# A change to a kernel

A Trainium2 kernel in Tile for eight cores. Each change is traced through the code before it is run; then its result is given, and at the end why.

## The inputs

From the reference program:

~~~python
kernel_name = 'mk_xattn_ffn_d2_seqx_r8_b34d01'
~~~

The reference program's inputs, by name, type and shape, before any split over the cores:

~~~text
x: bfloat16 [2, 512, 128]
ctx_1024: bfloat16 [2, 77, 128]
L0_xattn_conv_w: bfloat16 [4, 128, 128]
L0_xattn_conv_b: bfloat16 [128]
L0_ffn_router_w: bfloat16 [8, 128]
L0_ffn_router_b: bfloat16 [8]
L0_ffn_W: bfloat16 [8, 128, 256]
L0_ffn_V: bfloat16 [8, 128, 256]
L0_ffn_W_out: bfloat16 [8, 256, 128]
L1_xattn_Wq: bfloat16 [128, 128]
L1_xattn_bq: bfloat16 [128]
L1_xattn_Wk: bfloat16 [128, 128]
L1_xattn_bk: bfloat16 [128]
L1_xattn_Wv: bfloat16 [128, 128]
L1_xattn_bv: bfloat16 [128]
L1_xattn_Wo: bfloat16 [128, 128]
L1_xattn_bo: bfloat16 [128]
L1_ffn_router_w: bfloat16 [160, 128]
L1_ffn_expert_bias: bfloat16 [160]
L1_ffn_w_gate: bfloat16 [160, 64, 128]
L1_ffn_w_down: bfloat16 [160, 128, 64]
L1_ffn_w_gate_shared: bfloat16 [64, 128]
L1_ffn_w_down_shared: bfloat16 [128, 64]
~~~

## The kernel

This version passes the check below.

~~~python
import numpy as np
import concourse.bass as bass
from concourse import mybir
F32 = mybir.dt.float32
BF = mybir.dt.bfloat16
OP = mybir.AluOpType
ACT = mybir.ActivationFunctionType
AX = mybir.AxisListType
GROUPS = [list(range(8))]
def input_shard_spec():
    e = ("core_a", "core_b", "hbm")
    return {
        "x": ("core_a", None, None),
        "ctx_1024": ("core_a", None, None),
        "L1_ffn_w_gate": (e, None, None),
        "L1_ffn_w_down": (e, None, None),
    }
def _tables():
    p = np.arange(128)
    a = np.zeros((128, 216), np.float32)
    a[:, 4:132] = np.eye(128)
    b = np.zeros((128, 336), np.float32)
    b[:, 0:128] = p[:, None] < p[None, :]
    b[:, 128:132] = (p[:, None] // 8) % 4 == np.arange(4)[None, :]
    for r in range(8):
        for s in range(8):
            b[:, 144 + r * 24 + s] = s // 4 == r // 4
            b[:, 144 + r * 24 + 8 + s] = s // 4 < r // 4
            b[:, 144 + r * 24 + 16 + s] = (s // 4 == r // 4) and s % 4 < r % 4
    for q in range(4):
        for m in range(5):
            a[:, 196 + q * 5 + m] = m > 0 or q > 0
    import ml_dtypes
    return np.eye(128, dtype=np.float32), a.astype(ml_dtypes.bfloat16), b.astype(ml_dtypes.bfloat16)
def kernel(tc, ins, outs):
    nc = tc.nc
    out = outs[0]
    f_np, a_np, b_np = _tables()
    f_d = nc.inline_tensor(f_np, name="tab_f")
    a_d = nc.inline_tensor(a_np, name="tab_a")
    b_d = nc.inline_tensor(b_np, name="tab_b")
    V, S, G, T = nc.vector, nc.scalar, nc.gpsimd, nc.tensor
    with tc.sbuf_pool(name="w", bufs=1) as wp, tc.sbuf_pool(name="s", bufs=2) as sp, \
         tc.psum_pool(name="ps", bufs=6) as pp, tc.psum_pool(name="pacc", bufs=1) as pa:
        def W(shape, dt, name):
            return wp.tile(shape, dt, name=name)
        def PS(shape, dt=F32, name="ps"):
            return pp.tile(shape, dt, tag="ps", name=name)
        u_d = tc.dram_tile([96, 128], BF, name="u_d")
        selall = W([128, 8, 8], BF, "selall")
        wtg = W([128, 8, 1280], BF, "wtg")
        wta = W([128, 8, 512], BF, "wta")
        wtb = W([128, 8, 768], BF, "wtb")
        fin = [W([64, 8, 128], BF, "fin%d" % i) for i in range(2)]
        with tc.collective(replica_groups=GROUPS, shared_outs=[selall[:], wtg[:], wta[:], wtb[:], fin[0][:], fin[1][:]], sems=6) as cc, \
             tc.manual_schedule():
            s_cnt, s_wg, s_wd, s_we, *s_fin = cc.sems
            x = ins["x"][:, :, :].rearrange("b s d -> (b s) d")
            ctx_d = ins["ctx_1024"][:, :, :].rearrange("b s d -> (b s) d")
            own = W([128, 4, 128], BF, "own")
            x80 = W([80, 128], BF, "x80")
            tb = W([128, 216], BF, "tb")
            tb2 = W([128, 336], BF, "tb2")
            idf = W([128, 128], F32, "idf")
            ctx = W([77, 128], BF, "ctx")
            convw = W([128, 4, 128], BF, "convw")
            rows = W([1, 936], BF, "rows")
            r0w = W([8, 128], BF, "r0w")
            V0 = W([128, 8, 256], BF, "V0")
            W0 = W([128, 8, 256], BF, "W0")
            WO0 = W([128, 8, 2, 128], BF, "WO0")
            wgn = W([128, 10, 128], BF, "wgn")
            wdn = W([128, 1280], BF, "wdn")
            wn = W([128, 4, 128], BF, "wn")
            r1w = W([80, 2, 128], BF, "r1w")
            wgs = W([64, 128], BF, "wgs")
            wds = W([128, 64], BF, "wds")
            RB = {"L0_xattn_conv_b": (0, 128), "L0_ffn_router_b": (128, 8), "L1_xattn_bq": (136, 128), "L1_xattn_bk": (264, 128),
                  "L1_xattn_bv": (392, 128), "L1_xattn_bo": (520, 128), "L1_ffn_expert_bias": (648, 160)}
            def row(k):
                o, n = RB[k]
                return rows[:, o:o + n]
            def load_row(eng, k):
                eng.dma_start(out=row(k), in_=ins[k][:].unsqueeze(0))
            nc.sync.dma_start(out=own[:], in_=x.rearrange("(p j) d -> p j d", j=4))
            S.dma_start(out=tb[:], in_=a_d[:, :])
            nc.sync.dma_start(out=x80[:], in_=x[252:332, :])
            S.dma_start(out=ctx[:], in_=ctx_d)
            S.preload_act_table(ACT.Silu)
            load_row(G, "L0_xattn_conv_b")
            load_row(G, "L0_ffn_router_b")
            G.dma_start(out=r0w[:], in_=ins["L0_ffn_router_w"][:, :])
            nc.sync.dma_start(out=convw[:], in_=ins["L0_xattn_conv_w"][:, :, :].rearrange("k i o -> i k o"))
            wg_rows = ins["L1_ffn_w_gate"][:, :, :].rearrange("e i h -> (e i) h")
            nc.sync.dma_start(out=wgn[:, 0:8, :], in_=wg_rows[0:1024, :].rearrange("(s p c) h -> p s c h", s=2, c=4))
            nc.sync.dma_start(out=idf[:], in_=f_d[:, :])
            nc.sync.dma_start(out=wgn[:, 8:10, :], in_=wg_rows[1024:1280, :].rearrange("(p c) h -> p c h", c=2))
            def load_l0(h):
                sl = slice(4 * h, 4 * h + 4)
                nc.sync.dma_start(out=V0[:, sl, :], in_=ins["L0_ffn_V"][sl, :, :].rearrange("e d f -> d e f"))
                nc.sync.dma_start(out=W0[:, sl, :], in_=ins["L0_ffn_W"][sl, :, :].rearrange("e d f -> d e f"))
            load_l0(0)
            load_l0(1)
            nc.sync.dma_start(out=r1w[:], in_=ins["L1_ffn_router_w"][:, :].rearrange("(c p) h -> p c h", p=80))
            nc.sync.dma_start(out=wgs[:], in_=ins["L1_ffn_w_gate_shared"][:, :])
            nc.sync.dma_start(out=wds[:], in_=ins["L1_ffn_w_down_shared"][:, :])
            for h in range(2):
                sl = slice(4 * h, 4 * h + 4)
                nc.sync.dma_start(out=WO0[:, sl, :, :], in_=ins["L0_ffn_W_out"][sl, :, :].rearrange("e (p c) d -> p e c d", c=2))
            nc.sync.dma_start(out=tb2[:], in_=b_d[:, :])
            for i, k in enumerate(("Wk", "Wv", "Wq", "Wo")):
                nc.sync.dma_start(out=wn[:, i, :], in_=ins["L1_xattn_" + k][:, :])
            idb = tb[:, 4:132]
            tri = tb2[:, 0:128]
            m4 = tb2[:, 128:132]
            wide = W([128, 512], BF, "wide")
            V.memset(wide[:], 1.0)
            onesb = wide[:, 0:128]
            one1 = wide[0:1, 0:128]
            mhalf = W([128, 1], F32, "mhalf")
            V.memset(mhalf[:], -0.5)
            lncT = W([128, 4, 128], BF, "lncT")
            V.memset(lncT[:], 0.0)
            crow = W([1, 128], BF, "crow")
            V.memset(crow[:], 0.0)
            V.memset(crow[:, 60:64], 1.0)
            sB = W([128, 128], BF, "sB")
            V.memset(sB[:], 0.0)
            sC = W([77, 128], BF, "sC")
            V.memset(sC[:], 0.0)
            va = W([77, 16, 9], BF, "va")
            V.memset(va[:], 1.0)
            pidv = V.partition_id()
            qv = V.snap(pidv % 4)
            s2 = V.snap(qv // 3 + 87)
            pidt = T.partition_id()
            qt = T.snap(pidt % 4)
            j1 = T.snap((qt + 3) % 4)
            s1 = T.snap((qt + 3) // 4 + 8)
            j2 = T.snap((qt + 1) % 4)
            def keep_warm(n, dst):
                for _ in range(n):
                    T.matmul(dst, lhsT=onesb, rhs=wide[:], start=True, stop=True)
            def warm(n):
                if n:
                    keep_warm(n, PS([128, 512], F32, "wm")[:])
            dum = pa.tile([128, 512], F32, name="dum", tag="py1")
            def stats(src, name, n=128):
                st = wp.tile([128, 6], F32, name=name + "_st")
                mv = wp.tile([128, 2], F32, name=name + "_mv")
                V.bn_stats(out=st[0:n, :], in_=src)
                V.bn_aggr(out=mv[0:n, :], in_=st[0:n, :])
                r = wp.tile([128, 1], F32, name=name + "_r")
                v = wp.tile([128, 1], F32, name=name + "_v")
                V.tensor_scalar(out=v[0:n, :], in0=mv[0:n, 1:2], scalar1=1e-5, scalar2=None, op0=OP.add)
                G.tensor_tensor(out=r[0:n, :], in0=v[0:n, :], in1=mhalf[0:n, :], op=OP.pow)
                return mv, r
            V.tensor_copy(sB[:, 64:128], tb[:, bass.ds(s2, 64)])
            psrc = PS([128, 128], F32, "psrc")
            T.matmul(psrc[:], lhsT=tb[0:64, bass.ds(s1, 128)], rhs=own[0:64, bass.ds(j1, 1), :].rearrange("p a d -> p (a d)"), start=True, stop=False)
            T.matmul(psrc[:], lhsT=sB[:], rhs=own[:, bass.ds(j2, 1), :].rearrange("p a d -> p (a d)"), start=False, stop=True)
            mvc, rc = stats(x80[:], "lc", 80)
            V.tensor_copy(sC[:, 108:128], tb[0:77, 1:81].rearrange("s (m q) -> s q m", q=4)[:, bass.ds(qv, 1), :].rearrange("s a m -> s (a m)"))
            V.tensor_copy(crow[:, 59:60], tb[0:1, bass.ds(qv * 5 + 196, 1)])
            mvs = W([128, 2], F32, "ls_mv")
            st_s = W([128, 6], F32, "ls_st")
            V.bn_stats(out=st_s[:], in_=psrc[:])
            V.bn_aggr(out=mvs[:], in_=st_s[:])
            pcomp = PS([128, 128], F32, "pcomp")
            T.matmul(pcomp[:], lhsT=idb, rhs=own[:, bass.ds(qt, 1), :].rearrange("p a d -> p (a d)"), start=True, stop=False)
            T.matmul(pcomp[:], lhsT=sC[:], rhs=ctx[:], start=False, stop=False)
            T.matmul(pcomp[:], lhsT=crow[:], rhs=row("L0_xattn_conv_b"), start=False, stop=False)
            lnc = W([80, 128], BF, "lnc")
            V.tensor_scalar(out=lnc[:], in0=x80[:], scalar1=mvc[0:80, 0:1], scalar2=rc[0:80, :], op0=OP.subtract, op1=OP.mult)
            pt = PS([128, 80], BF, "pt")
            T.transpose(pt[:], lnc[:], idb[0:80, 0:80])
            rs = W([128, 1], F32, "ls_r")
            vs = W([128, 1], F32, "ls_v")
            V.tensor_scalar(out=vs[:], in0=mvs[:, 1:2], scalar1=1e-5, scalar2=None, op0=OP.add)
            G.tensor_tensor(out=rs[:], in0=vs[:], in1=mhalf[:], op=OP.pow)
            xc = W([128, 128], F32, "xc")
            V.tensor_scalar(out=xc[:], in0=psrc[:], scalar1=mvs[:, 0:1], scalar2=None, op0=OP.subtract)
            V.tensor_tensor(out=lncT[:, :, 59:64],
                            in0=pt[:].rearrange("i (m q k) -> i q k m", q=4, k=4)[:, bass.ds(qv, 1), :, :].rearrange("i a k m -> i (a k) m"),
                            in1=tb[:, bass.ds(qv * 5 + 196, 5)].unsqueeze(1).to_broadcast([128, 4, 5]), op=OP.mult)
            for k in ("L1_xattn_bk", "L1_xattn_bv", "L1_xattn_bq", "L1_xattn_bo"):
                load_row(G, k)
            for k in range(4):
                T.matmul(pcomp[:], lhsT=lncT[:, k, :], rhs=convw[:, k, :], start=False, stop=(k == 3))
            x1 = W([128, 128], F32, "x1")
            V.scalar_tensor_tensor(out=x1[:], in0=xc[:], scalar=rs[:], in1=pcomp[:], op0=OP.mult, op1=OP.add)
            pr = PS([128, 8], BF, "pr")
            T.transpose(pr[:], r0w[:], idb[0:8, 0:8])
            r0T = W([128, 8], F32, "r0T")
            S.copy(r0T[:], pr[:])
            mine = W([128, 2, 10, 128], BF, "mine")
            def flip(m, g, eng):
                ptw = PS([128, 5, 128], BF, "ptw")
                for j in range(5):
                    b = 5 * g + j
                    if m == 0:
                        src = wgn[:, b, :]
                    elif b < 8:
                        src = wdn[:, (b // 4) * 512:(b // 4 + 1) * 512].rearrange("h (p c) -> h c p", c=4)[:, b % 4, :]
                    else:
                        src = wdn[:, 1024:1280].rearrange("h (p c) -> h c p", c=2)[:, b - 8, :]
                    T.transpose(ptw[:, j, :], src, idb)
                if eng is S:
                    S.copy(mine[:, m, 5 * g:5 * g + 5, :], ptw[:])
                else:
                    V.tensor_copy(mine[:, m, 5 * g:5 * g + 5, :], ptw[:])
            flip(0, 0, S)
            flip(0, 1, S)
            mv1, rs1 = stats(x1[:], "n1")
            load_row(G, "L1_ffn_expert_bias")
            xb1 = W([128, 128], BF, "xb1")
            V.tensor_scalar(out=xb1[:], in0=x1[:], scalar1=mv1[:, 0:1], scalar2=rs1[:], op0=OP.subtract, op1=OP.mult)
            xn1 = W([128, 128], F32, "xn1")
            V.tensor_scalar(out=xn1[:], in0=x1[:], scalar1=mv1[:, 0:1], scalar2=rs1[:], op0=OP.subtract, op1=OP.mult)
            keep_warm(3, dum[:])
            pTb1 = PS([128, 128], BF, "pTb1")
            T.transpose(pTb1[:], xb1[:], idb)
            t1b = W([128, 128], BF, "t1b")
            S.copy(t1b[:], pTb1[:])
            pT1 = PS([128, 128], F32, "pT1")
            T.transpose(pT1[:], xn1[:], idf[:])
            t1f = W([128, 128], F32, "t1f")
            V.tensor_copy(t1f[:], pT1[:])
            py = [pa.tile([128, 4, 128], F32, name="py%d" % i) for i in range(2)]
            plg = PS([128, 8], F32, "plg")
            T.matmul(plg[:], lhsT=one1, rhs=row("L0_ffn_router_b"), start=True, stop=False)
            pvs, pws_, hhs = {}, {}, {}
            def l0_v(g):
                pv = PS([128, 4, 128], F32, "pv")
                for j in range(4):
                    e, c = 2 * g + j // 2, j % 2
                    T.matmul(pv[:, j, :], lhsT=V0[:, e, c::2], rhs=t1b[:], start=True, stop=True)
                sv = sp.tile([128, 4, 128], BF, tag="sv", name="sv", bufs=4)
                S.activation(out=sv[:], in_=pv[:], func=ACT.Silu)
                pvs[g] = sv
            def l0_w(g):
                pw = PS([128, 4, 128], F32, "pw")
                for j in range(4):
                    e, c = 2 * g + j // 2, j % 2
                    T.matmul(pw[:, j, :], lhsT=W0[:, e, c::2], rhs=t1b[:], start=True, stop=True)
                pws_[g] = pw
            def l0_mul(g):
                hh = sp.tile([128, 4, 128], BF, tag="hh", name="hh", bufs=4)
                V.tensor_tensor(out=hh[:], in0=pvs[g][:], in1=pws_[g][:], op=OP.mult)
                hhs[g] = hh
            def l0_down(g):
                for j in range(2):
                    e = 2 * g + j
                    for c in range(2):
                        T.matmul(py[e // 4][:, e % 4, :], lhsT=hhs[g][:, 2 * j + c, :], rhs=WO0[:, e, c, :], start=(c == 0), stop=(c == 1))
            l0_v(0)
            l0_v(1)
            T.matmul(plg[:], lhsT=t1f[:], rhs=r0T[:], start=False, stop=True)
            mx = W([128, 8], F32, "mx")
            V.max(out=mx[:], in_=plg[:])
            sel = W([128, 8], BF, "sel")
            V.tensor_scalar(out=sel[:], in0=plg[:], scalar1=mx[:, 1:2], scalar2=None, op0=OP.is_ge)
            cc.remote_dma_broadcast_einops(selall[:], sel[:], remote_sem=s_cnt, repeat="R p f -> S p R f")
            V.memset(wdn[0:1, 0:1], 0.0)
            nc.sync.dma_start(out=wdn[:].rearrange("h (e i) -> h e i", i=64), in_=ins["L1_ffn_w_down"][:, :, :].rearrange("e h i -> h e i"))
            hs = W([128, 1], F32, "hs")
            G.tensor_scalar(out=hs[:], in0=mx[:, 0:1], scalar1=mx[:, 1:2], scalar2=-0.5, op0=OP.add, op1=OP.mult)
            th = W([128, 8], F32, "th")
            l0_w(0)
            l0_v(2)
            S.activation(out=th[:], in_=plg[:], func=ACT.Tanh, bias=hs[:], scale=1.0)
            l0_w(1)
            l0_w(2)
            l0_mul(0)
            l0_mul(1)
            l0_v(3)
            l0_w(3)
            pw0 = W([128, 8], F32, "pw0")
            G.tensor_scalar(out=pw0[:], in0=th[:], scalar1=0.5, scalar2=0.5, op0=OP.mult, op1=OP.add)
            l0_mul(2)
            gj = W([1, 1], BF, "gj")
            G.tensor_copy(gj[:], hhs[1][0:1, 0, 0:1])
            cc.remote_dma_broadcast_einops(wtg[:], mine[:, 0, :, :].rearrange("p a b -> p (a b)"), remote_sem=s_wg, repeat="R p f -> S p R f")
            pws = W([128, 8], F32, "pws")
            G.tensor_tensor(out=pws[:], in0=pw0[:], in1=sel[:], op=OP.mult)
            l0_down(0)
            l0_down(1)
            cc.wait_inc(s_cnt, 16, acquire=[selall[:]])
            sm3 = W([128, 3, 8, 8], BF, "sm3")
            V.tensor_tensor(out=sm3[:], in0=selall[:].unsqueeze(1).to_broadcast([128, 3, 8, 8]),
                            in1=tb2[:, bass.ds(pidv * 24 + 144, 24)].rearrange("p (k r) -> p k r", k=3).unsqueeze(3).to_broadcast([128, 3, 8, 8]), op=OP.mult)
            wT = W([128, 4, 128], BF, "wT")
            ptq = PS([128, 4, 128], BF, "ptq")
            for i in range(4):
                T.transpose(ptq[:, i, :], wn[:, i, :], idb)
            pct = PS([128, 77], BF, "pct")
            T.transpose(pct[:], ctx[:], idb[0:77, 0:77])
            ctxT = W([128, 77], BF, "ctxT")
            S.copy(wT[:], ptq[:])
            S.copy(ctxT[:], pct[:])
            warm(1)
            ppre = PS([128, 64], F32, "ppre")
            for k, l in enumerate((tri, onesb, idb)):
                T.matmul(ppre[:], lhsT=l, rhs=sm3[:, k, :, :].rearrange("p r e -> p (r e)"), start=(k == 0), stop=(k == 2))
            l0_mul(3)
            l0_down(2)
            pre = W([128, 8], F32, "pre")
            V.tensor_reduce(out=pre[:], in_=ppre[:].rearrange("p (r e) -> p e r", r=8), axis=AX.X, op=OP.add)
            w0 = W([128, 8], F32, "w0")
            V.scalar_tensor_tensor(out=w0[:], in0=pre[:], scalar=256.0, in1=pws[:], op0=OP.is_lt, op1=OP.mult)
            l0_down(3)
            pk = PS([128, 77], F32, "pk")
            T.matmul(pk[:], lhsT=wT[:, 0, :], rhs=ctxT[:], start=True, stop=False)
            T.matmul(pk[:], lhsT=row("L1_xattn_bk"), rhs=onesb[0:1, 0:77], start=False, stop=True)
            pvv = PS([77, 128], F32, "pvv")
            T.matmul(pvv[:], lhsT=ctxT[:], rhs=wT[:, 1, :], start=True, stop=False)
            T.matmul(pvv[:], lhsT=onesb[0:1, 0:77], rhs=row("L1_xattn_bv"), start=False, stop=True)
            sacc = W([128, 8, 128], BF, "sacc")
            psum4 = PS([128, 128], F32, "psum4")
            V.tensor_tensor(out=sacc[:, 4:8, :], in0=py[1][:], in1=w0[:, 4:8].unsqueeze(2).to_broadcast([128, 4, 128]), op=OP.mult)
            for e in range(4):
                S.mul(sacc[:, e, :], py[0][:, e, :], w0[:, e:e + 1])
            for i, e in enumerate((0, 1, 4, 5, 6, 7, 2, 3)):
                T.matmul(psum4[:], lhsT=idb, rhs=sacc[:, e, :], start=(i == 0), stop=(i == 7))
            warm(3)
            kT = W([128, 77], BF, "kT")
            S.mul(kT[:], pk[:], 8.0 ** -0.5)
            S.copy(va[:, :, 0:8], pvv[:].rearrange("p (h d) -> p h d", d=8))
            S.preload_act_table(ACT.Exp)
            x2 = W([128, 128], F32, "x2")
            V.tensor_tensor(out=x2[:], in0=x1[:], in1=psum4[:], op=OP.add)
            mv2, rs2 = stats(x2[:], "n2")
            kbd = W([128, 4, 77], BF, "kbd")
            G.tensor_tensor(out=kbd[:], in0=kT[:].unsqueeze(1).to_broadcast([128, 4, 77]),
                            in1=m4.unsqueeze(2).to_broadcast([128, 4, 77]), op=OP.mult)
            r1T = W([128, 160], F32, "r1T")
            pr1 = PS([128, 160], BF, "pr1")
            for c in range(2):
                T.transpose(pr1[:, 80 * c:80 * c + 80], r1w[:, c, :], idb[0:80, 0:80])
            rbp = W([1, 160], BF, "rbp")
            eb = row("L1_ffn_expert_bias")
            for src, dst, cp in ((pr1[:], r1T, S.copy), (eb, rbp, G.tensor_copy)):
                v = src.rearrange("p (r x) -> p r x", x=20)
                cp(dst[:, 0:64].rearrange("p (r x) -> p r x", x=8), v[:, :, 0:8])
                cp(dst[:, 64:160].rearrange("p (x r) -> p x r", r=8), src.rearrange("p (r x) -> p x r", x=20)[:, 8:20, :])
            psh = PS([128, 2, 128], BF, "psh")
            T.transpose(psh[:, 0, 0:64], wgs[:], idb[0:64, 0:64])
            T.transpose(psh[0:64, 1, :], wds[:], idb)
            wgsT = W([128, 64], BF, "wgsT")
            wdsT = W([64, 128], BF, "wdsT")
            S.copy(wgsT[:], psh[:, 0, 0:64])
            S.copy(wdsT[:], psh[0:64, 1, :])
            flip(1, 0, S)
            flip(1, 1, S)
            dum2 = pa.tile([128, 512], F32, name="dum2", tag="py1")
            cc.remote_dma_broadcast_einops(wta[:], mine[:, 1, 0:4, :].rearrange("p a b -> p (a b)"), remote_sem=s_wd, repeat="R p f -> S p R f")
            cc.remote_dma_broadcast_einops(wtb[:], mine[:, 1, 4:10, :].rearrange("p a b -> p (a b)"), remote_sem=s_we, repeat="R p f -> S p R f")
            xn2 = W([128, 128], BF, "xn2")
            V.tensor_scalar(out=xn2[:], in0=x2[:], scalar1=mv2[:, 0:1], scalar2=rs2[:], op0=OP.subtract, op1=OP.mult)
            keep_warm(4, dum2[:])
            pT2 = PS([128, 128], BF, "pT2")
            T.transpose(pT2[:], xn2[:], idb)
            t2b = W([128, 128], BF, "t2b")
            V.tensor_copy(t2b[:], pT2[:])
            pq = PS([128, 128], F32, "pq")
            T.matmul(pq[:], lhsT=row("L1_xattn_bq"), rhs=one1, start=True, stop=False)
            T.matmul(pq[:], lhsT=wT[:, 2, :], rhs=t2b[:], start=False, stop=True)
            qT = W([128, 128], BF, "qT")
            V.tensor_copy(qT[:], pq[:])
            nmb = W([128, 16], BF, "nmb")
            pavs = pa.tile([128, 16, 9], F32, name="pavs", tag="py0")
            psts = {}
            def att_s(g):
                psx = PS([128, 4, 77], F32, "psx")
                T.matmul(psx[:], lhsT=qT[32 * g:32 * g + 32, :], rhs=kbd[32 * g:32 * g + 32, :, :], start=True, stop=True)
                V.tensor_reduce(out=nmb[:, 4 * g:4 * g + 4], in_=psx[:], axis=AX.X, op=OP.max, negate=True)
            def att_t(g):
                pst = PS([77, 4, 128], F32, "pst")
                psts[g] = pst
                for j in range(4):
                    T.matmul(pst[:, j, :], lhsT=kbd[32 * g:32 * g + 32, j, :], rhs=qT[32 * g:32 * g + 32, :], start=(j == 0), stop=False, skip_group_check=True)
            def att_m(g):
                for j in range(4):
                    h = 4 * g + j
                    T.matmul(psts[g][:, j, :], lhsT=nmb[:, h:h + 1].to_broadcast([128, 77]), rhs=idb, start=False, stop=(j == 3), skip_group_check=True)
            def att_e(g):
                pe = sp.tile([77, 4, 128], BF, tag="pe", name="pe", bufs=4)
                S.activation(out=pe[:], in_=psts[g][:], func=ACT.Exp)
                for j in range(4):
                    T.matmul(pavs[:, 4 * g + j, :], lhsT=pe[:, j, :], rhs=va[:, 4 * g + j, :], start=True, stop=True)
            selm = W([64, 8, 128], BF, "selm")
            G.tensor_copy(selm[:].rearrange("p r (e i) -> p (r e) i", i=16), idb[0:64, 0:64].unsqueeze(2).to_broadcast([64, 64, 16]))
            keep_warm(1, dum2[:])
            for g in range(4):
                att_s(g)
            att_t(0)
            att_t(1)
            keep_warm(2, dum2[:])
            att_m(0)
            att_t(2)
            att_m(1)
            att_t(3)
            att_m(2)
            att_m(3)
            keep_warm(1, dum2[:])
            for g in range(4):
                att_e(g)
            keep_warm(3, dum2[:])
            S.preload_act_table(ACT.Silu)
            rec = W([128, 16], F32, "rec")
            V.reciprocal(rec[:], pavs[:, :, 8])
            att = W([128, 16, 8], BF, "att")
            V.tensor_tensor(out=att[:], in0=pavs[:, :, 0:8], in1=rec[:].unsqueeze(2).to_broadcast([128, 16, 8]), op=OP.mult)
            paT = PS([128, 128], BF, "paT")
            T.transpose(paT[:], att[:].rearrange("p h d -> p (h d)"), idb)
            aT = W([128, 128], BF, "aT")
            V.tensor_copy(aT[:], paT[:])
            pao = PS([128, 128], F32, "pao")
            T.matmul(pao[:], lhsT=one1, rhs=row("L1_xattn_bo"), start=True, stop=False)
            T.matmul(pao[:], lhsT=aT[:], rhs=wT[:, 3, :], start=False, stop=True)
            x3 = W([128, 128], F32, "x3")
            V.tensor_tensor(out=x3[:], in0=x2[:], in1=pao[:], op=OP.add)
            mv3, rs3 = stats(x3[:], "n3")
            xb3 = W([128, 128], BF, "xb3")
            V.tensor_scalar(out=xb3[:], in0=x3[:], scalar1=mv3[:, 0:1], scalar2=rs3[:], op0=OP.subtract, op1=OP.mult)
            xn3 = W([128, 128], F32, "xn3")
            V.tensor_scalar(out=xn3[:], in0=x3[:], scalar1=mv3[:, 0:1], scalar2=rs3[:], op0=OP.subtract, op1=OP.mult)
            keep_warm(5, dum2[:])
            pTb3 = PS([128, 128], BF, "pTb3")
            T.transpose(pTb3[:], xb3[:], idb)
            t3b = W([128, 128], BF, "t3b")
            S.copy(t3b[:], pTb3[:])
            pT3 = PS([128, 128], F32, "pT3")
            T.transpose(pT3[:], xn3[:], idf[:])
            t3f = W([128, 128], F32, "t3f")
            V.tensor_copy(t3f[:], pT3[:])
            cc.wait_inc(s_wg, 16, acquire=[wtg[:]])
            groups = [[(r, 512 * s + 128 * c) for c in range(4)] for s in range(2) for r in range(8)]
            groups += [[(r, 1024 + 128 * c) for r in (2 * i, 2 * i + 1) for c in range(2)] for i in range(4)]
            sgs, hws = {}, {}
            def gate(g):
                pg = PS([128, 4, 128], F32, "pg")
                for j, (r, o) in enumerate(groups[g]):
                    T.matmul(pg[:, j, :], lhsT=wtg[:, r, o:o + 128], rhs=t3b[:], start=True, stop=True)
                sg = W([128, 4, 128], BF, "sg%d" % g)
                S.activation(out=sg[:], in_=pg[:], func=ACT.Silu)
                sgs[g] = sg
            def down(g):
                for j, (r, o) in enumerate(groups[g]):
                    T.matmul(pyr[:], lhsT=hws[g][:, j, :], rhs=wta[:, r, o:o + 128] if o < 512 else wtb[:, r, o - 512:o - 384],
                             start=(g == 0 and j == 0), stop=(g == 19 and j == 3))
            def mul(g, eng):
                hw = W([128, 4, 128], BF, "hw%d" % g)
                if g < 16:
                    eng.tensor_tensor(out=hw[:], in0=sgs[g][:], in1=cB[:, g, :].unsqueeze(1).to_broadcast([128, 4, 128]), op=OP.mult)
                else:
                    o = 16 + 2 * (g - 16)
                    eng.tensor_tensor(out=hw[:].rearrange("p (a c) t -> p a c t", a=2), in0=sgs[g][:].rearrange("p (a c) t -> p a c t", a=2),
                                      in1=cB[:, o:o + 2, :].unsqueeze(2).to_broadcast([128, 2, 2, 128]), op=OP.mult)
                hws[g] = hw
            pyr = pa.tile([128, 128], F32, name="pyr", tag="py0")
            pys = pa.tile([128, 128], F32, name="pys", tag="py1")
            gate(0)
            pl1 = PS([128, 160], F32, "pl1")
            T.matmul(pl1[:], lhsT=one1, rhs=rbp[:], start=True, stop=False)
            T.matmul(pl1[:], lhsT=t3f[:], rhs=r1T[:], start=False, stop=True)
            th1 = W([128, 160], F32, "th1")
            S.activation(out=th1[:], in_=pl1[:], func=ACT.Tanh, scale=0.5)
            psg = PS([64, 128], F32, "psg")
            T.matmul(psg[:], lhsT=wgsT[:], rhs=t3b[:], start=True, stop=True)
            hsg = W([64, 128], BF, "hsg")
            S.activation(out=hsg[:], in_=psg[:], func=ACT.Silu)
            gate(1)
            mx1 = W([128, 8], F32, "mx1")
            V.max(out=mx1[:], in_=pl1[:])
            th2 = W([128, 160], F32, "th2")
            V.tensor_scalar(out=th2[:], in0=th1[:], scalar1=1.0, scalar2=None, op0=OP.add)
            su = W([128, 1], F32, "su")
            uz = W([128, 160], BF, "uz")
            V.scalar_tensor_tensor(out=uz[:], in0=pl1[:], scalar=mx1[:, 7:8], in1=th2[:], op0=OP.is_ge, op1=OP.mult, accum_out=su[:])
            gate(2)
            cB = W([128, 24, 128], BF, "cB")
            def spread():
                puT = PS([96, 2, 128], BF, "puT")
                T.transpose(puT[:, 1, :], uz[:, 64:160], idb)
                T.transpose(puT[0:64, 0, :], uz[:, 0:64], idb)
                uBC = W([96, 128], BF, "uBC")
                V.tensor_copy(uBC[:], puT[:, 1, :])
                uA = W([64, 128], BF, "uA")
                V.tensor_copy(uA[:], puT[0:64, 0, :])
                nc.sync.dma_start(out=u_d[:, :], in_=uBC[:])
                nc.sync.dma_start(out=cB[:, 8:16, :].rearrange("p r t -> p (r t)"),
                                  in_=u_d[0:64, :].rearrange("(e r) t -> e (r t)", r=8).unsqueeze(1).to_broadcast([8, 16, 1024]))
                nc.sync.dma_start(out=cB[:, 16:24, :].rearrange("p r t -> p (r t)"),
                                  in_=u_d[64:96, :].rearrange("(e r) t -> e (r t)", r=8).unsqueeze(1).to_broadcast([4, 32, 1024]))
                return uA
            def cgroup(i):
                pcb = PS([128, 4, 128], F32, "pcb")
                for j in range(4):
                    T.matmul(pcb[:, j, :], lhsT=selm[:, 4 * i + j, :], rhs=uA[:], start=True, stop=True)
                return pcb
            def evac(i, pcb):
                V.tensor_copy(cB[:, 4 * i:4 * i + 4, :], pcb[:])
            gate(3)
            gate(4)
            uA = spread()
            gate(5)
            c0 = cgroup(0)
            c1 = cgroup(1)
            gate(6)
            evac(0, c0)
            evac(1, c1)
            T.matmul(pys[:], lhsT=hsg[:], rhs=wdsT[:], start=True, stop=True)
            cc.wait_inc(s_wd, 16, acquire=[wta[:]])
            cc.wait_inc(s_we, 16, acquire=[wtb[:]])
            POOLG = (12, 13)
            nmul = 0
            for k in ("g7 g8 g9 g10 g11 g12 d0 g13 d1 g14 d2 d3 g15 d4 d5 g16 d6 d7 g17 d8 g18 d9 d10 g19 d11 d14 d12 d15 d13 d16 "
                      "d17 d18 d19").split():
                g = int(k[1:])
                if k[0] == "g":
                    gate(g)
                    if g == 12:
                        mul(0, V)
                        for i in POOLG:
                            if i <= 12:
                                mul(i, G)
                        nmul = 1
                    continue
                while nmul <= g:
                    if nmul not in hws:
                        mul(nmul, G if nmul in POOLG else V)
                    nmul += 1
                    if nmul == 10:
                        x3s = W([128, 128], F32, "x3s")
                        V.tensor_tensor(out=x3s[:], in0=x3[:], in1=pys[:], op=OP.add)
                        nrm = W([128, 1], F32, "nrm")
                        V.tensor_scalar(out=nrm[:], in0=su[:], scalar1=0.4, scalar2=0.8e-9, op0=OP.mult, op1=OP.add)
                        nf = W([128, 1], F32, "nf")
                        V.reciprocal(nf[:], nrm[:])
                down(g)
            x4 = W([128, 128], BF, "x4")
            V.scalar_tensor_tensor(out=x4[:], in0=pyr[:], scalar=nf[:], in1=x3s[:], op0=OP.mult, op1=OP.add)
            for i in range(2):
                cc.remote_dma_broadcast_einops(fin[i][:], x4[64 * i:64 * i + 64, :], remote_sem=s_fin[i], repeat="R p f -> S p R f")
            ov = out[:, :, :].rearrange("b (p q) d -> p b q d", q=4)
            for i in range(2):
                cc.wait_inc(s_fin[i], 16, acquire=[fin[i][:]])
                nc.sync.dma_start(out=ov[64 * i:64 * i + 64], in_=fin[i][:].rearrange("p (b q) d -> p b q d", q=4))
~~~

## The check

Each version is built for the chip and then run in the instruction-level simulator with its race detector on. The run must end, and the outputs must be finite and agree with the reference within bounds. A version can fail by a data race, a semaphore race, a deadlock, NaN or inf, wrong values, a read of memory that it has not written, or a refusal by the build. The simulator fills memory that was never written with NaN and refuses most reads of bytes that still belong to an earlier tile. Tile gives a tile its slot at its first write; tiles of one tag take their slots in the order in which the code first writes them, while other ready work may be reordered; a deadlock over slots is found when the kernel is built.

## Change 1, to the kernel above

~~~diff
--- before.py
+++ after.py
@@ -128,6 +128,10 @@
             V.memset(sB[:], 0.0)
             sC = W([77, 128], BF, "sC")
             V.memset(sC[:], 0.0)
+            wgsT = W([128, 128], BF, "wgsT")
+            V.memset(wgsT[:], 0.0)
+            wdsT = W([128, 128], BF, "wdsT")
+            V.memset(wdsT[:], 0.0)
             va = W([77, 16, 9], BF, "va")
             V.memset(va[:], 1.0)
             pidv = V.partition_id()
@@ -155,6 +159,16 @@
                 V.tensor_scalar(out=v[0:n, :], in0=mv[0:n, 1:2], scalar1=1e-5, scalar2=None, op0=OP.add)
                 G.tensor_tensor(out=r[0:n, :], in0=v[0:n, :], in1=mhalf[0:n, :], op=OP.pow)
                 return mv, r
+            def normed(x, mv, r, name, both):
+                xc = W([128, 128], F32, name + "_xc")
+                V.tensor_scalar(out=xc[:], in0=x[:], scalar1=mv[:, 0:1], scalar2=None, op0=OP.subtract)
+                xb = W([128, 128], BF, name + "_xb")
+                V.tensor_scalar(out=xb[:], in0=xc[:], scalar1=r[:], scalar2=None, op0=OP.mult)
+                if not both:
+                    return xb
+                xn = W([128, 128], F32, name + "_xn")
+                S.mul(xn[:], xc[:], r[:])
+                return xb, xn
             V.tensor_copy(sB[:, 64:128], tb[:, bass.ds(s2, 64)])
             psrc = PS([128, 128], F32, "psrc")
             T.matmul(psrc[:], lhsT=tb[0:64, bass.ds(s1, 128)], rhs=own[0:64, bass.ds(j1, 1), :].rearrange("p a d -> p (a d)"), start=True, stop=False)
@@ -183,7 +197,7 @@
             V.tensor_tensor(out=lncT[:, :, 59:64],
                             in0=pt[:].rearrange("i (m q k) -> i q k m", q=4, k=4)[:, bass.ds(qv, 1), :, :].rearrange("i a k m -> i (a k) m"),
                             in1=tb[:, bass.ds(qv * 5 + 196, 5)].unsqueeze(1).to_broadcast([128, 4, 5]), op=OP.mult)
-            for k in ("L1_xattn_bk", "L1_xattn_bv", "L1_xattn_bq", "L1_xattn_bo"):
+            for k in ("L1_xattn_bk", "L1_xattn_bv", "L1_xattn_bq"):
                 load_row(G, k)
             for k in range(4):
                 T.matmul(pcomp[:], lhsT=lncT[:, k, :], rhs=convw[:, k, :], start=False, stop=(k == 3))
@@ -213,10 +227,8 @@
             flip(0, 1, S)
             mv1, rs1 = stats(x1[:], "n1")
             load_row(G, "L1_ffn_expert_bias")
-            xb1 = W([128, 128], BF, "xb1")
-            V.tensor_scalar(out=xb1[:], in0=x1[:], scalar1=mv1[:, 0:1], scalar2=rs1[:], op0=OP.subtract, op1=OP.mult)
-            xn1 = W([128, 128], F32, "xn1")
-            V.tensor_scalar(out=xn1[:], in0=x1[:], scalar1=mv1[:, 0:1], scalar2=rs1[:], op0=OP.subtract, op1=OP.mult)
+            load_row(G, "L1_xattn_bo")
+            xb1, xn1 = normed(x1, mv1, rs1, "n1", True)
             keep_warm(3, dum[:])
             pTb1 = PS([128, 128], BF, "pTb1")
             T.transpose(pTb1[:], xb1[:], idb)
@@ -244,9 +256,9 @@
                     e, c = 2 * g + j // 2, j % 2
                     T.matmul(pw[:, j, :], lhsT=W0[:, e, c::2], rhs=t1b[:], start=True, stop=True)
                 pws_[g] = pw
-            def l0_mul(g):
+            def l0_mul(g, eng):
                 hh = sp.tile([128, 4, 128], BF, tag="hh", name="hh", bufs=4)
-                V.tensor_tensor(out=hh[:], in0=pvs[g][:], in1=pws_[g][:], op=OP.mult)
+                eng.tensor_tensor(out=hh[:], in0=pvs[g][:], in1=pws_[g][:], op=OP.mult)
                 hhs[g] = hh
             def l0_down(g):
                 for j in range(2):
@@ -271,24 +283,23 @@
             S.activation(out=th[:], in_=plg[:], func=ACT.Tanh, bias=hs[:], scale=1.0)
             l0_w(1)
             l0_w(2)
-            l0_mul(0)
-            l0_mul(1)
+            l0_mul(0, V)
+            l0_mul(1, V)
             l0_v(3)
             l0_w(3)
             pw0 = W([128, 8], F32, "pw0")
             G.tensor_scalar(out=pw0[:], in0=th[:], scalar1=0.5, scalar2=0.5, op0=OP.mult, op1=OP.add)
-            l0_mul(2)
-            gj = W([1, 1], BF, "gj")
-            G.tensor_copy(gj[:], hhs[1][0:1, 0, 0:1])
             cc.remote_dma_broadcast_einops(wtg[:], mine[:, 0, :, :].rearrange("p a b -> p (a b)"), remote_sem=s_wg, repeat="R p f -> S p R f")
             pws = W([128, 8], F32, "pws")
             G.tensor_tensor(out=pws[:], in0=pw0[:], in1=sel[:], op=OP.mult)
-            l0_down(0)
-            l0_down(1)
             cc.wait_inc(s_cnt, 16, acquire=[selall[:]])
             sm3 = W([128, 3, 8, 8], BF, "sm3")
             V.tensor_tensor(out=sm3[:], in0=selall[:].unsqueeze(1).to_broadcast([128, 3, 8, 8]),
                             in1=tb2[:, bass.ds(pidv * 24 + 144, 24)].rearrange("p (k r) -> p k r", k=3).unsqueeze(3).to_broadcast([128, 3, 8, 8]), op=OP.mult)
+            l0_mul(2, V)
+            l0_mul(3, V)
+            l0_down(0)
+            l0_down(1)
             wT = W([128, 4, 128], BF, "wT")
             ptq = PS([128, 4, 128], BF, "ptq")
             for i in range(4):
@@ -296,33 +307,37 @@
             pct = PS([128, 77], BF, "pct")
             T.transpose(pct[:], ctx[:], idb[0:77, 0:77])
             ctxT = W([128, 77], BF, "ctxT")
-            S.copy(wT[:], ptq[:])
-            S.copy(ctxT[:], pct[:])
-            warm(1)
             ppre = PS([128, 64], F32, "ppre")
             for k, l in enumerate((tri, onesb, idb)):
                 T.matmul(ppre[:], lhsT=l, rhs=sm3[:, k, :, :].rearrange("p r e -> p (r e)"), start=(k == 0), stop=(k == 2))
-            l0_mul(3)
             l0_down(2)
+            l0_down(3)
+            pyb = W([128, 4, 128], BF, "pyb")
+            S.copy(pyb[:], py[0][:])
+            S.copy(ctxT[:], pct[:])
+            warm(1)
             pre = W([128, 8], F32, "pre")
             V.tensor_reduce(out=pre[:], in_=ppre[:].rearrange("p (r e) -> p e r", r=8), axis=AX.X, op=OP.add)
             w0 = W([128, 8], F32, "w0")
             V.scalar_tensor_tensor(out=w0[:], in0=pre[:], scalar=256.0, in1=pws[:], op0=OP.is_lt, op1=OP.mult)
-            l0_down(3)
-            pk = PS([128, 77], F32, "pk")
-            T.matmul(pk[:], lhsT=wT[:, 0, :], rhs=ctxT[:], start=True, stop=False)
-            T.matmul(pk[:], lhsT=row("L1_xattn_bk"), rhs=onesb[0:1, 0:77], start=False, stop=True)
-            pvv = PS([77, 128], F32, "pvv")
-            T.matmul(pvv[:], lhsT=ctxT[:], rhs=wT[:, 1, :], start=True, stop=False)
-            T.matmul(pvv[:], lhsT=onesb[0:1, 0:77], rhs=row("L1_xattn_bv"), start=False, stop=True)
             sacc = W([128, 8, 128], BF, "sacc")
             psum4 = PS([128, 128], F32, "psum4")
-            V.tensor_tensor(out=sacc[:, 4:8, :], in0=py[1][:], in1=w0[:, 4:8].unsqueeze(2).to_broadcast([128, 4, 128]), op=OP.mult)
-            for e in range(4):
-                S.mul(sacc[:, e, :], py[0][:, e, :], w0[:, e:e + 1])
-            for i, e in enumerate((0, 1, 4, 5, 6, 7, 2, 3)):
-                T.matmul(psum4[:], lhsT=idb, rhs=sacc[:, e, :], start=(i == 0), stop=(i == 7))
-            warm(3)
+            for e in (4, 6):
+                V.tensor_tensor(out=sacc[:, e:e + 2, :], in0=py[1][:, e - 4:e - 2, :], in1=w0[:, e:e + 2].unsqueeze(2).to_broadcast([128, 2, 128]), op=OP.mult)
+            G.tensor_tensor(out=sacc[:, 2:4, :], in0=pyb[:, 2:4, :], in1=w0[:, 2:4].unsqueeze(2).to_broadcast([128, 2, 128]), op=OP.mult)
+            for e in range(2):
+                S.mul(sacc[:, e, :], pyb[:, e, :], w0[:, e:e + 1])
+            S.copy(wT[:], ptq[:])
+            for i in range(8):
+                T.matmul(psum4[:], lhsT=idb, rhs=sacc[:, i, :], start=(i == 0), stop=(i == 7))
+            pk = PS([128, 77], F32, "pk")
+            T.matmul(pk[:], lhsT=row("L1_xattn_bk"), rhs=onesb[0:1, 0:77], start=True, stop=False)
+            pvv = PS([77, 128], F32, "pvv")
+            T.matmul(pvv[:], lhsT=onesb[0:1, 0:77], rhs=row("L1_xattn_bv"), start=True, stop=False)
+            warm(1)
+            T.matmul(pk[:], lhsT=wT[:, 0, :], rhs=ctxT[:], start=False, stop=True)
+            T.matmul(pvv[:], lhsT=ctxT[:], rhs=wT[:, 1, :], start=False, stop=True)
+            warm(2)
             kT = W([128, 77], BF, "kT")
             S.mul(kT[:], pk[:], 8.0 ** -0.5)
             S.copy(va[:, :, 0:8], pvv[:].rearrange("p (h d) -> p h d", d=8))
@@ -346,36 +361,38 @@
             psh = PS([128, 2, 128], BF, "psh")
             T.transpose(psh[:, 0, 0:64], wgs[:], idb[0:64, 0:64])
             T.transpose(psh[0:64, 1, :], wds[:], idb)
-            wgsT = W([128, 64], BF, "wgsT")
-            wdsT = W([64, 128], BF, "wdsT")
-            S.copy(wgsT[:], psh[:, 0, 0:64])
-            S.copy(wdsT[:], psh[0:64, 1, :])
+            S.copy(wgsT[:, 0:64], psh[:, 0, 0:64])
+            S.copy(wdsT[0:64, :], psh[0:64, 1, :])
             flip(1, 0, S)
             flip(1, 1, S)
             dum2 = pa.tile([128, 512], F32, name="dum2", tag="py1")
             cc.remote_dma_broadcast_einops(wta[:], mine[:, 1, 0:4, :].rearrange("p a b -> p (a b)"), remote_sem=s_wd, repeat="R p f -> S p R f")
             cc.remote_dma_broadcast_einops(wtb[:], mine[:, 1, 4:10, :].rearrange("p a b -> p (a b)"), remote_sem=s_we, repeat="R p f -> S p R f")
-            xn2 = W([128, 128], BF, "xn2")
-            V.tensor_scalar(out=xn2[:], in0=x2[:], scalar1=mv2[:, 0:1], scalar2=rs2[:], op0=OP.subtract, op1=OP.mult)
-            keep_warm(4, dum2[:])
+            xn2 = normed(x2, mv2, rs2, "n2", False)
+            keep_warm(1, dum2[:])
             pT2 = PS([128, 128], BF, "pT2")
             T.transpose(pT2[:], xn2[:], idb)
+            pq = PS([128, 128], F32, "pq")
+            T.matmul(pq[:], lhsT=row("L1_xattn_bq"), rhs=one1, start=True, stop=False)
+            keep_warm(1, dum2[:])
             t2b = W([128, 128], BF, "t2b")
             V.tensor_copy(t2b[:], pT2[:])
-            pq = PS([128, 128], F32, "pq")
-            T.matmul(pq[:], lhsT=row("L1_xattn_bq"), rhs=one1, start=True, stop=False)
             T.matmul(pq[:], lhsT=wT[:, 2, :], rhs=t2b[:], start=False, stop=True)
             qT = W([128, 128], BF, "qT")
             V.tensor_copy(qT[:], pq[:])
             nmb = W([128, 16], BF, "nmb")
-            pavs = pa.tile([128, 16, 9], F32, name="pavs", tag="py0")
+            pav = pa.tile([128, 512], F32, name="pav", tag="py0")
+            pavs = pav[:, 0:144].rearrange("p (h d) -> p h d", d=9)
+            def warm_att(n):
+                for _ in range(n):
+                    T.matmul(pav[:, 144:512], lhsT=onesb, rhs=wide[:, 0:368], start=True, stop=True)
             psts = {}
             def att_s(g):
                 psx = PS([128, 4, 77], F32, "psx")
                 T.matmul(psx[:], lhsT=qT[32 * g:32 * g + 32, :], rhs=kbd[32 * g:32 * g + 32, :, :], start=True, stop=True)
                 V.tensor_reduce(out=nmb[:, 4 * g:4 * g + 4], in_=psx[:], axis=AX.X, op=OP.max, negate=True)
             def att_t(g):
-                pst = PS([77, 4, 128], F32, "pst")
+                pst = pa.tile([77, 4, 128], F32, name="pst2", tag="py1") if g == 2 else PS([77, 4, 128], F32, "pst")
                 psts[g] = pst
                 for j in range(4):
                     T.matmul(pst[:, j, :], lhsT=kbd[32 * g:32 * g + 32, j, :], rhs=qT[32 * g:32 * g + 32, :], start=(j == 0), stop=False, skip_group_check=True)
@@ -388,24 +405,20 @@
                 S.activation(out=pe[:], in_=psts[g][:], func=ACT.Exp)
                 for j in range(4):
                     T.matmul(pavs[:, 4 * g + j, :], lhsT=pe[:, j, :], rhs=va[:, 4 * g + j, :], start=True, stop=True)
-            selm = W([64, 8, 128], BF, "selm")
-            G.tensor_copy(selm[:].rearrange("p r (e i) -> p (r e) i", i=16), idb[0:64, 0:64].unsqueeze(2).to_broadcast([64, 64, 16]))
-            keep_warm(1, dum2[:])
+            warm_att(1)
             for g in range(4):
                 att_s(g)
             att_t(0)
             att_t(1)
-            keep_warm(2, dum2[:])
-            att_m(0)
             att_t(2)
-            att_m(1)
             att_t(3)
-            att_m(2)
-            att_m(3)
-            keep_warm(1, dum2[:])
+            for g in range(4):
+                att_m(g)
+            warm_att(1)
             for g in range(4):
                 att_e(g)
-            keep_warm(3, dum2[:])
+            dum3 = pa.tile([128, 512], F32, name="dum3", tag="py1")
+            keep_warm(3, dum3[:])
             S.preload_act_table(ACT.Silu)
             rec = W([128, 16], F32, "rec")
             V.reciprocal(rec[:], pavs[:, :, 8])
@@ -415,17 +428,17 @@
             T.transpose(paT[:], att[:].rearrange("p h d -> p (h d)"), idb)
             aT = W([128, 128], BF, "aT")
             V.tensor_copy(aT[:], paT[:])
+            acc = pa.tile([128, 288], F32, name="acc", tag="py0")
+            pl1, pyr = acc[:, 0:160], acc[:, 160:288]
+            T.matmul(pl1, lhsT=one1, rhs=rbp[:], start=True, stop=False)
             pao = PS([128, 128], F32, "pao")
             T.matmul(pao[:], lhsT=one1, rhs=row("L1_xattn_bo"), start=True, stop=False)
             T.matmul(pao[:], lhsT=aT[:], rhs=wT[:, 3, :], start=False, stop=True)
             x3 = W([128, 128], F32, "x3")
             V.tensor_tensor(out=x3[:], in0=x2[:], in1=pao[:], op=OP.add)
             mv3, rs3 = stats(x3[:], "n3")
-            xb3 = W([128, 128], BF, "xb3")
-            V.tensor_scalar(out=xb3[:], in0=x3[:], scalar1=mv3[:, 0:1], scalar2=rs3[:], op0=OP.subtract, op1=OP.mult)
-            xn3 = W([128, 128], F32, "xn3")
-            V.tensor_scalar(out=xn3[:], in0=x3[:], scalar1=mv3[:, 0:1], scalar2=rs3[:], op0=OP.subtract, op1=OP.mult)
-            keep_warm(5, dum2[:])
+            xb3, xn3 = normed(x3, mv3, rs3, "n3", True)
+            keep_warm(7, dum3[:])
             pTb3 = PS([128, 128], BF, "pTb3")
             T.transpose(pTb3[:], xb3[:], idb)
             t3b = W([128, 128], BF, "t3b")
@@ -447,7 +460,7 @@
                 sgs[g] = sg
             def down(g):
                 for j, (r, o) in enumerate(groups[g]):
-                    T.matmul(pyr[:], lhsT=hws[g][:, j, :], rhs=wta[:, r, o:o + 128] if o < 512 else wtb[:, r, o - 512:o - 384],
+                    T.matmul(pyr, lhsT=hws[g][:, j, :], rhs=wta[:, r, o:o + 128] if o < 512 else wtb[:, r, o - 512:o - 384],
                              start=(g == 0 and j == 0), stop=(g == 19 and j == 3))
             def mul(g, eng):
                 hw = W([128, 4, 128], BF, "hw%d" % g)
@@ -458,65 +471,57 @@
                     eng.tensor_tensor(out=hw[:].rearrange("p (a c) t -> p a c t", a=2), in0=sgs[g][:].rearrange("p (a c) t -> p a c t", a=2),
                                       in1=cB[:, o:o + 2, :].unsqueeze(2).to_broadcast([128, 2, 2, 128]), op=OP.mult)
                 hws[g] = hw
-            pyr = pa.tile([128, 128], F32, name="pyr", tag="py0")
-            pys = pa.tile([128, 128], F32, name="pys", tag="py1")
+            shp = pa.tile([128, 256], F32, name="shp", tag="py1")
+            psg, pys = shp[:, 0:128], shp[:, 128:256]
             gate(0)
-            pl1 = PS([128, 160], F32, "pl1")
-            T.matmul(pl1[:], lhsT=one1, rhs=rbp[:], start=True, stop=False)
-            T.matmul(pl1[:], lhsT=t3f[:], rhs=r1T[:], start=False, stop=True)
-            th1 = W([128, 160], F32, "th1")
-            S.activation(out=th1[:], in_=pl1[:], func=ACT.Tanh, scale=0.5)
-            psg = PS([64, 128], F32, "psg")
-            T.matmul(psg[:], lhsT=wgsT[:], rhs=t3b[:], start=True, stop=True)
-            hsg = W([64, 128], BF, "hsg")
-            S.activation(out=hsg[:], in_=psg[:], func=ACT.Silu)
+            T.matmul(pl1, lhsT=t3f[:], rhs=r1T[:], start=False, stop=True)
+            T.matmul(psg, lhsT=wgsT[:], rhs=t3b[:], start=True, stop=True)
             gate(1)
             mx1 = W([128, 8], F32, "mx1")
-            V.max(out=mx1[:], in_=pl1[:])
+            V.max(out=mx1[:], in_=pl1)
+            th1 = W([128, 160], F32, "th1")
+            S.activation(out=th1[:], in_=pl1, func=ACT.Tanh, scale=0.5)
             th2 = W([128, 160], F32, "th2")
             V.tensor_scalar(out=th2[:], in0=th1[:], scalar1=1.0, scalar2=None, op0=OP.add)
             su = W([128, 1], F32, "su")
             uz = W([128, 160], BF, "uz")
-            V.scalar_tensor_tensor(out=uz[:], in0=pl1[:], scalar=mx1[:, 7:8], in1=th2[:], op0=OP.is_ge, op1=OP.mult, accum_out=su[:])
+            V.scalar_tensor_tensor(out=uz[:], in0=pl1, scalar=mx1[:, 7:8], in1=th2[:], op0=OP.is_ge, op1=OP.mult, accum_out=su[:])
+            hsg = W([128, 128], BF, "hsg")
+            S.activation(out=hsg[:], in_=psg, func=ACT.Silu)
             gate(2)
             cB = W([128, 24, 128], BF, "cB")
             def spread():
-                puT = PS([96, 2, 128], BF, "puT")
-                T.transpose(puT[:, 1, :], uz[:, 64:160], idb)
-                T.transpose(puT[0:64, 0, :], uz[:, 0:64], idb)
+                puT = PS([96, 128], BF, "puT")
+                T.transpose(puT[:], uz[:, 64:160], idb)
                 uBC = W([96, 128], BF, "uBC")
-                V.tensor_copy(uBC[:], puT[:, 1, :])
-                uA = W([64, 128], BF, "uA")
-                V.tensor_copy(uA[:], puT[0:64, 0, :])
+                V.tensor_copy(uBC[:], puT[:])
                 nc.sync.dma_start(out=u_d[:, :], in_=uBC[:])
                 nc.sync.dma_start(out=cB[:, 8:16, :].rearrange("p r t -> p (r t)"),
                                   in_=u_d[0:64, :].rearrange("(e r) t -> e (r t)", r=8).unsqueeze(1).to_broadcast([8, 16, 1024]))
                 nc.sync.dma_start(out=cB[:, 16:24, :].rearrange("p r t -> p (r t)"),
                                   in_=u_d[64:96, :].rearrange("(e r) t -> e (r t)", r=8).unsqueeze(1).to_broadcast([4, 32, 1024]))
-                return uA
             def cgroup(i):
                 pcb = PS([128, 4, 128], F32, "pcb")
                 for j in range(4):
-                    T.matmul(pcb[:, j, :], lhsT=selm[:, 4 * i + j, :], rhs=uA[:], start=True, stop=True)
+                    T.matmul(pcb[:, j, :], lhsT=uz[:, 32 * i + 8 * j:32 * i + 8 * j + 8].unsqueeze(2).to_broadcast([128, 8, 16]), rhs=idb, start=True, stop=True)
                 return pcb
             def evac(i, pcb):
                 V.tensor_copy(cB[:, 4 * i:4 * i + 4, :], pcb[:])
-            gate(3)
-            gate(4)
-            uA = spread()
-            gate(5)
+            for g in range(3, 7):
+                gate(g)
+            spread()
             c0 = cgroup(0)
             c1 = cgroup(1)
-            gate(6)
             evac(0, c0)
             evac(1, c1)
-            T.matmul(pys[:], lhsT=hsg[:], rhs=wdsT[:], start=True, stop=True)
+            gate(7)
+            T.matmul(pys, lhsT=hsg[:], rhs=wdsT[:], start=True, stop=True)
             cc.wait_inc(s_wd, 16, acquire=[wta[:]])
             cc.wait_inc(s_we, 16, acquire=[wtb[:]])
-            POOLG = (12, 13)
+            POOLG = (8, 9)
             nmul = 0
-            for k in ("g7 g8 g9 g10 g11 g12 d0 g13 d1 g14 d2 d3 g15 d4 d5 g16 d6 d7 g17 d8 g18 d9 d10 g19 d11 d14 d12 d15 d13 d16 "
-                      "d17 d18 d19").split():
+            for k in ("g8 g9 g10 g11 g12 g13 d0 d1 d2 g14 d3 d4 d5 d6 g15 d7 g16 g17 g18 g19 d10 d11 d12 d8 d13 d14 d15 d9 "
+                      "d16 d17 d18 d19").split():
                 g = int(k[1:])
                 if k[0] == "g":
                     gate(g)
@@ -533,14 +538,14 @@
                     nmul += 1
                     if nmul == 10:
                         x3s = W([128, 128], F32, "x3s")
-                        V.tensor_tensor(out=x3s[:], in0=x3[:], in1=pys[:], op=OP.add)
+                        V.tensor_tensor(out=x3s[:], in0=x3[:], in1=pys, op=OP.add)
                         nrm = W([128, 1], F32, "nrm")
                         V.tensor_scalar(out=nrm[:], in0=su[:], scalar1=0.4, scalar2=0.8e-9, op0=OP.mult, op1=OP.add)
                         nf = W([128, 1], F32, "nf")
                         V.reciprocal(nf[:], nrm[:])
                 down(g)
             x4 = W([128, 128], BF, "x4")
-            V.scalar_tensor_tensor(out=x4[:], in0=pyr[:], scalar=nf[:], in1=x3s[:], op0=OP.mult, op1=OP.add)
+            V.scalar_tensor_tensor(out=x4[:], in0=pyr, scalar=nf[:], in1=x3s[:], op0=OP.mult, op1=OP.add)
             for i in range(2):
                 cc.remote_dma_broadcast_einops(fin[i][:], x4[64 * i:64 * i + 64, :], remote_sem=s_fin[i], repeat="R p f -> S p R f")
             ov = out[:, :, :].rearrange("b (p q) d -> p b q d", q=4)
~~~

### Trace

1. The hunks, in order.
- `wgsT`, `wdsT` become [128,128] and are zeroed early by V.
- `normed` is added: a centred F32 tile, a bf16 tile, and optionally an F32 tile from `S.mul`.
- The `L1_xattn_bo` load moves later on G, and `xb1, xn1` come from `normed`.
- `l0_mul` takes an engine, `gj` goes, mul 2 moves behind `sm3` and mul 3 moves up to follow it, and downs 0 and 1 follow them.
- `S.copy(wT[:], ptq[:])` moves later, `pyb` copies `py[0]`, `sacc` is split over V, G and S, and the `pk`/`pvv` bias matmuls go first.
- `pav` (tag py0) holds `pavs` plus warm-up columns 144:512; `pst2` and `dum3` use tag py1.
- `selm` and `uA` go; `cgroup` reads `uz` directly.
- `acc` (py0) holds `pl1` 0:160 and `pyr` 160:288; `shp` (py1) holds `psg` 0:128 and `pys` 128:256.
- `POOLG` becomes (8, 9), and the gate/down order changes.

2. Padded shared weights. Does anything read unwritten columns? V zeros all of `wgsT` and `wdsT`; S then writes `wgsT[:, 0:64]` and `wdsT[0:64, :]`, a tracked write-after-write. `psg` is now [128,128] with rows 64 to 127 equal to 0. Silu(0) is 0, and `hsg` rows 64 to 127 meet zero rows of `wdsT`. The product equals the old 64-row product.

3. `normed`. V writes `xc = x - mean`, V writes `xb = xc * r`, and `S.mul(xn[:], xc[:], r[:])` uses the [128,1] F32 operand form already used with `w0`. Names n1_xc, n1_xb and n1_xn do not collide with stats' n1_st, n1_mv, n1_r, n1_v. The n2 call has `both` False and returns one tile; the other two unpack two. The values are (x-mean)*r as before.

4. The moved `bo` row. Bytes 520:648 of `rows` are written by a G DMA in the n1 section; the first read is the `pao` matmul much later in code. Tile places the wait. Nothing reads `L1_xattn_bo` between.

5. Layer 0 order and the six "ps" slots. Could a first write wait for a release that stands behind it? At `l0_w(2)` the live tiles are pw 0, 1 and 2 (`plg` ends at `th`). Muls 0 and 1 free two; at `l0_w(3)` pw 2, pw 3 and a passing pv are live. Muls 2 and 3 stand before `ptq`'s first write. Then `ptq`, `pct`, `ppre` are live: three. `ctxT` frees `pct`, the warm tile has no reader, and `pre` frees `ppre`. `psum4` comes with `ptq`: two. After `S.copy(wT...)`, `psum4`, `pk`, `pvv` and one warm tile make four. Never six, so no slot cycle.

6. Can the moved muls hang behind the `s_cnt` wait? V now does `sm3` before mul 2. `sm3` needs `selall` from all cores, whose sending depends on `sel`, traced before. `sel` needs `plg`, which needs neither mul 2 nor any down. No circle. The `hh` tag has four buffers for four tiles.

7. Removing `gj`. Its only effect was to make G read `hhs[1]` before the `wtg` broadcast. Its source `mine[:, 0]` is written by `flip(0, ...)` on S, still a traced dependency, and `wtg` has no other writer. The receiver still has `cc.wait_inc(s_wg, 16, acquire=[wtg[:]])`. Only timing changes.

8. The sum. `S.copy(pyb[:], py[0][:])` follows downs 0 to 3, so experts 0 to 3 are complete. V covers 4:6 and 6:8 from `py[1]` (its slices 0:2 and 2:4), G covers 2:4 from `pyb`, S covers 0 and 1. All eight slices are written before the eight matmuls. The Trainium skill (PSUM) says GpSimd cannot touch PSUM: G reads only `pyb` and `w0`, both SBUF, so that suspicion ends.

9. `pk` and `pvv`. Bias first with start=True, product with start=False, stop=True. The warm matmul between writes its own bank. The sum is intact, and `wT` and `ctxT` are copied before the products.

10. Tag py1, one buffer: `dum`, `py[1]`, `dum2`, `pst2`, `dum3`, `shp`. Is an older tile used after a newer first write? `dum2` is last used by the second `keep_warm(1, dum2[:])`, before `att_t(2)`. `pst2` is last read by `att_e(2)`, before `dum3`'s first write. `dum3` ends with `keep_warm(7, ...)`, before `psg`. Clean.

11. Tag py0: `py[0]`, `pav`, `acc`. `py[0]` is last read by the `pyb` copy. `pav` is last read by `rec` and `att`; `acc` is first written after the `paT` transpose, which itself needs `att`. No cycle on T.

12. Warm-up inside `pav`. Each `warm_att` has start=True and so clears the bank's written bits. Does that lose attention sums? By the Trainium skill (PSUM), the flag clears bits over the bank and not data. Each `pavs` matmul is a one-shot start/stop, so nothing accumulates; both warm calls also precede `att_e`. Columns 144:512 are 368 wide, matching `wide[:, 0:368]`, and nobody reads them.

13. `acc`: `pl1` opens with the bias, and `t3f` closes it with start=False. No `pyr` write stands between. `pyr` starts at d0, which needs `hws[0]`, hence `cB`, hence `uz`, which reads `pl1` after max and tanh. So the bank clear comes after every `pl1` read. Max on V and tanh on S share the bank; Tile orders two engines on one bank.

14. `shp`: `hsg` reads `psg` before `pys` is written, since `pys` uses `hsg` as lhsT. No accumulation is open.

15. `cgroup`. lhsT is `uz[:, 32i+8j : 32i+8j+8]` broadcast to [128,8,16], 128 columns. Output row e*16+k, token t gives uz[t, 32i+8j+e]. The old `selm` slice r=4i+j gave uA[8r+e, t], the same element. For i=1, j=3 the slice is 56:64, inside the 64. The step-0 stationary form appears in `nmb[...].to_broadcast([128, 77])`; a third dimension is new here, though the pattern still stays inside each partition.

16. `spread`. `puT` is [96,128] from `uz[:, 64:160]`, and `uBC` feeds `u_d` with 96 rows. cB 0:8 come from c0 and c1, 8:24 from DMA. `puT`, c0, c1 and gates are at most four ps tiles.

17. Order. Gates 0 to 7 come ahead, then 8 to 19. At g12: mul 0 on V, muls 8 and 9 on G, with `sgs` 8 and 9 present. d1 to d7 make muls 1 to 7. At d10 the loop skips 8 and 9, reaches `nmul == 10`, writes `x3s` and `nf`, then mul 10. d8 and d9 find their tiles. All twenty downs occur once; d0 starts and d19 stops last. Each gate precedes its mul. `pys` stands before `x3s`.

18. Attention slots: psx tiles are freed by V at once, and pst 0, 1 and 3 occupy three ps slots. `att_m` now follows all `att_t` calls, in separate banks. No shortage.

19. The weighing. No fault was found. The riskiest new access is `pl1` and `pyr` sharing one bank, closed by `uz` reading `pl1` before anything that leads to `down(0)`. Next is the three-dimensional broadcast stationary operand, whose acceptance by the build is the remaining doubt. The forecast is that it passes.

Verdict before the run: it passes the check (chance of passing: 82 in 100).

### Result

The version was refused by the build.

~~~text
AssertionError: matmul: the stationary operand (lhsT) lowers to [[160, 128], [1, 8], [0, 16]], which must be a [K, M] pattern with exactly one free dimension (got 3 dims including the partition dim); slice or rearrange lhsT so its free dims merge (the compiler back end: "RHS AP can only have one free dimension")
~~~

## Trying a fix

The message refuses a stationary operand that lowers to [[160, 128], [1, 8], [0, 16]]. Row step 160 with 128 partitions is `uz`; step 1, count 8 is `uz[:, 32 * i + 8 * j:32 * i + 8 * j + 8]`; step 0, count 16 is the broadcast in `cgroup`. Steps 1 and 0 cannot merge, so two free dimensions remain where one is allowed. The `lhsT` line that replaced `selm` set this off. `nmb[...]` broadcast to [128, 77] has one free dimension, and no other printed `lhsT` has two that fail to merge. A repair that keeps this matmul must supply 128 stationary columns with one step. Writing the 16-fold repeat into an SBUF tile once gives contiguous slices of 8 * 16 columns and keeps `selm` and `uA` removed; restoring those two would undo that part.

~~~diff
--- before.py
+++ after.py
@@ -504,5 +504,5 @@
                 pcb = PS([128, 4, 128], F32, "pcb")
                 for j in range(4):
-                    T.matmul(pcb[:, j, :], lhsT=uz[:, 32 * i + 8 * j:32 * i + 8 * j + 8].unsqueeze(2).to_broadcast([128, 8, 16]), rhs=idb, start=True, stop=True)
+                    T.matmul(pcb[:, j, :], lhsT=uzr[:, 32 * i + 8 * j:32 * i + 8 * j + 8, :].rearrange("p e k -> p (e k)"), rhs=idb, start=True, stop=True)
                 return pcb
             def evac(i, pcb):
@@ -511,4 +511,6 @@
                 gate(g)
             spread()
+            uzr = W([128, 64, 16], BF, "uzr")
+            V.tensor_copy(uzr[:], uz[:, 0:64].unsqueeze(2).to_broadcast([128, 64, 16]))
             c0 = cgroup(0)
             c1 = cgroup(1)
~~~

Each slice of `uzr` is 8 rows of 16 adjacent elements, so it merges to step 1, count 128. Column e*16+k holds `uz[t, 32i+8j+e]`, the value intended, and the copy between bf16 tiles is exact. `uzr` takes 2048 bytes per partition, as much as `selm` did, and the copy needs only `uz`, so no cycle arises. The build stopped before any simulation, so the change's new bank sharing and order remain the risk; recounting them shows no fault. Chance of passing: 85 in 100.

The patched version passed the check.

The run confirms that the build accepts the operand cut from `uzr` and that the whole changed kernel passes with the right values; the patched version was not run on a chip. It cures the fault. `selm` and `uA` stay removed. Given up is the copy-free read of `uz`: `cgroup` now waits for one more copy on V. The printed code shows no further place to mend.

## Why change 1 failed

The deciding rule comes from the build's message: the stationary operand of a matmul is a [K, M] pattern with exactly one free dimension. A repeat of each element inside a slice of several columns breaks it. Before the change `G.tensor_copy` made the repetition in `selm`, outside the matmul, and each `selm[:, 4 * i + j, :]` handed over 128 contiguous columns.

On a chip. The build refuses this version, so no program exists and nothing reaches a chip.

The trace in hindsight. Step 15 went wrong. It found the place and the right elements, but set down "a third dimension is new here, though the pattern still stays inside each partition" and closed on that. Staying inside a partition is not the test for a stationary operand; the number of free dimensions is. The operand that it compared, `nmb[:, h:h + 1].to_broadcast([128, 77])`, was therefore no precedent. Writing out the [step, count] pairs would have settled the question.

Step 19 named this operand as the remaining doubt, yet ranked it second and forecast a pass. The access that it ranked first, `pl1` and `pyr` in one bank, is unchanged in the patched version, which passed.

Step 4 says "Bytes 520:648"; these are elements of `rows`, in bf16, which changes nothing in its argument.

To carry over. When a change replaces a materialised lhsT by a broadcast view, write out its [step, count] pairs and check that the free dimensions merge into one; a repeat of each element inside a multi-column slice does not.
